# A change to a kernel

A Trainium2 kernel in raw Bass. Each change is traced through the code before it is run; then its result is given, and at the end why.

## The inputs

From the reference program:

~~~python
kernel_name = 'mk_gnn_preln_d4_gnn_r32_642b5a'
~~~

The reference program's inputs, by name, type and shape:

~~~text
x: float32 [3125, 128]
src: int32 [53125]
dst: int32 [53125]
edge_attr_128: float32 [53125, 128]
L0_gnn_W1: float32 [256, 128]
L0_gnn_b1: float32 [128]
L0_gnn_W2: float32 [128, 128]
L0_gnn_b2: float32 [128]
L1_gnn_u: float32 [32, 128]
L1_gnn_W1: float32 [256, 128]
L1_gnn_b1: float32 [128]
L1_gnn_W2: float32 [128, 128]
L1_gnn_b2: float32 [128]
L2_gnn_W1: float32 [128, 64]
L2_gnn_b1: float32 [64]
L2_gnn_W2: float32 [64, 128]
L2_gnn_b2: float32 [128]
L3_gnn_msg_w1: float32 [384, 128]
L3_gnn_msg_b1: float32 [128]
L3_gnn_msg_w2: float32 [128, 128]
L3_gnn_msg_b2: float32 [128]
L3_gnn_upd_w1: float32 [256, 128]
L3_gnn_upd_b1: float32 [128]
L3_gnn_upd_w2: float32 [128, 128]
L3_gnn_upd_b2: float32 [128]
~~~

## The kernel

This version passes the check below. Parts that the changes do not touch are left out, as marked.

~~~python
import numpy as np
import concourse.bass as bass
from concourse import mybir
from contextlib import ExitStack, contextmanager
F32 = mybir.dt.float32
I32 = mybir.dt.int32
BF16 = mybir.dt.bfloat16
F16 = mybir.dt.float16
U8 = mybir.dt.uint8
F8 = mybir.dt.float8e4
BYTES = {F32: 4, I32: 4, BF16: 2, F16: 2, U8: 1}
ALU = mybir.AluOpType
ACT = mybir.ActivationFunctionType
AX = mybir.AxisListType
P = 128
N, E, D, H2 = 3125, 53125, 128, 64
NB = -(-N // P)
NP = NB * P
NLAST = N - (NB - 1) * P
EC = -(-E // P)
# ... lines 21 to 23 left out
NK = NB + 1
G = 2
# ... lines 26 to 29 left out
SLOTS_OF = [-(-((E + NB * (g * P - 1)) // (g * P)) // BUF) * BUF for g in GS]
SLOTS = SLOTS_OF[1]
ST = -(-SLOTS // P)
RW = D + 2
BANK = 512
BANKS = -(-NP // BANK)
MB = 4
FL = 8
RING = 16
MR = 4
DG = 4
ZB = 8
# ... lines 42 to 47 stand in the diff
HBLOCKS = 16
WS = BANK // HBLOCKS
LIMIT = 16.0
CAP = 18 * P
CAP_LAST = 9 * P
FILLED = 15 * P
FILLED_LAST = 6 * P
KW = D + 1
# ... lines 56 to 62 left out
FAST, GENERAL = 0, 1
# ... lines 64 to 68 left out
WARM_PAIR = 3
WARM_SHORT = 12
LAST_BANK = 7
# ... lines 72 to 82 stand in the diff
    def at(self, n):
        return self.base.get(Signal.path, 0) + n
    def passed(self, n):
        self.base[Signal.path] = self.at(n)
@contextmanager
def path(which):
    Signal.path = which
    yield
    Signal.path = None
class Space:
    def __init__(self, flat, dt):
        self.flat, self.unit, self.used = flat, BYTES[dt], 0
# ... lines 95 to 98 left out
        first, self.used = self.used, self.used + size
# ... lines 100 to 108 left out
def banks():
    return [(k, BANK * k, min(BANK, NP - BANK * k)) for k in range(BANKS)]
def build(nc, x, src, dst, ea, l0, l1, l2, l3, out):
    ctx = ExitStack()
    with ctx:
        nc_ctx = ctx.enter_context(nc.allow_non_contiguous_dma(reason="small tables and bias columns"))
# ... lines 115 to 135 stand in the diff
            with nc.If(taken_here), path(GENERAL):
                with nc.Block(no_gpsimd_drain=True) as block:
                    @block.sync
                    def _(sp):
                        sp.sem_inc(cleared.h, 1)
                    @block.gpsimd
                    def _(pool):
                        pool.sem_inc(cleared.h, 1)
                    @block.vector
                    def _(dve):
                        dve.sem_inc(cleared.h, 1)
                    @block.scalar
                    def _(act):
                        act.sem_inc(cleared.h, 1)
                    @block.tensor
                    def _(pe):
                        pe.sem_inc(cleared.h, 1)
# ... lines 153 to 165 left out
        x_nm = sb("x_nm", [P, NB, D])
        h_t = sb("h_t", [P, NP])
        n_nm = sb("n_nm", [P, NB, D])
        n_flat = n_nm[:, :, :].rearrange("p b f -> p (b f)")
        hid_t = n_flat
        by_dst = sb("by_dst", [P, 2, NP])
        agg_dst, cnt_bc = by_dst[:, 0, :], by_dst[:, 1, :]
        agg_sum = sb("agg_sum", [P, NP])
        mean_bc = sb("mean_bc", [P, NP])
# ... lines 175 to 183 left out
        flags = sb("flags", [1, 2], I32)
# ... lines 185 to 188 left out
        iota = sb("iota", [P, P])
# ... lines 190 to 197 left out
        tail = Space(x_nm[:, :, :].rearrange("p b f -> p (b f)"), F32).take([P, (CAP - FILLED) // P * KW])
# ... lines 199 to 203 left out
        ones = sb("ones", [P, EC])
        ones_b = sb("ones_b", [P, P], BF16)
        zeros = sb("zeros", [1, BANK])
        w_l0 = sb("w_l0", [P, 2, D])
        w_l1 = sb("w_l1", [P, 2, D])
        w2_l0 = sb("w2_l0", [P, D])
        w2_l1 = sb("w2_l1", [P, D])
# ... lines 211 to 213 left out
        w2_msg = sb("w2_msg", [P, D])
        w_upd = sb("w_upd", [P, 2, D])
        w2_upd = sb("w2_upd", [P, D])
        b_cols = sb("b_cols", [P, 5])
# ... lines 218 to 223 left out
        win_f = sb("win_f", [1, PAIRS])
# ... lines 225 to 233 left out
        pair_far = grid_space.take([P, EC])
# ... lines 235 to 254 left out
        first = space.take([P, NK])
# ... lines 256 to 260 left out
        passed = space.take([P, ST, NB])
# ... lines 262 to 279 left out
        more_space = Space(agg_sum[:, :], F32)
# ... lines 281 to 283 left out
        block_of = more_space.take([P, EC])
# ... lines 285 to 291 stand in the diff
        iotas = signal("iotas")
        vec = signal("vec")
        vec2 = signal("vec2")
        turned_in = signal("turned_in")
        sums = signal("sums")
        tabs_out = signal("tabs_out")
        tabs_in = signal("tabs_in")
# ... lines 299 to 302 left out
        cleared = signal("cleared")
# ... lines 304 to 306 left out
        def stream_ones(pe, bank, times):
            for _ in range(times):
                pe.matmul(acc[:, bank * BANK:(bank + 1) * BANK].rearrange("p (a n) -> p a n", n=P), ones_b[:, :],
                          ones_b[:, :].rearrange("p (a n) -> p a n", a=1).broadcast_to([P, BANK // P, P]), start=True, stop=True)
# ... lines 311 to 330 left out
        with nc.Block() as block:
            @on(block.sync)
            def _(sp):
                def load(to, of):
                    sp.dma_start(to, of).then_inc(loaded.h, 16)
# ... lines 336 to 438 left out
            def load(to, of):
                sp.dma_start(to, of).then_inc(loaded.h, 16)
# ... lines 441 to 449 left out
        def order(which, at_start=None):
# ... lines 451 to 506 left out
                def _(pe):
                    pe.wait_ge(cnt_ready.h, cnt_ready.at(1))
                    pe.matmul(acc[:, 0:NK], lower[:, :], cnt[:, :], start=True, stop=True)
                    pe.matmul(acc[:, BANK:BANK + NK], ones[:, 0:P], cnt[:, :], start=True, stop=True).then_inc(sums.h, 1)
# ... lines 511 to 558 left out
                    def body(it, fresh, ends_here):
                        for q in range(ROWB):
                            if not fresh:
                                sp.wait_ge(rows_got[RING - ROWB + q].h, rows_got[RING - ROWB + q].at(0) + it * SC)
                            load_rows(sp, srow[:, q, :, :], q, it, ROWB, ends_here)
# ... lines 564 to 591 left out
        def place_and_count():
# ... lines 593 to 598 left out
            with nc.Block(no_gpsimd_drain=True) as block:
# ... lines 600 to 659 left out
                def _(dve):
# ... lines 661 to 689 left out
                    def collect(i):
                        first = dve.value_load(win_i[0:1, i:i + 1], min_val=0, max_val=NP - W)
# ... lines 692 to 703 left out
                    for i in range(PAIRS + 2):
# ... lines 705 to 713 left out
                        if i >= 2:
                            collect(i - 2)
                        if i % PG == 1 and g + 1 < GROUPS:
                            own_rank(g + 1)
# ... lines 718 to 724 stand in the diff
                    dve.tensor_scalar(bounds[:, 1, NB - 1:NB], iota[0:1, NB - 1:NB], float(CAP), float(CAP_LAST), ALU.mult, ALU.add).then_inc(vec.h, 1)
# ... lines 726 to 728 left out
                    dve.tensor_tensor(over[:, 1, :], bases[:, GROUPS % 2, 0:NB], bounds[:, 1, :], ALU.is_gt)
# ... lines 730 to 787 left out
        odd_all = sb("odd_all", [1, 4])
# ... lines 789 to 807 left out
        def sum_edges(which, rows_in, keep, to):
# ... lines 809 to 812 left out
            with nc.Block(no_gpsimd_drain=True) as block:
# ... lines 814 to 826 left out
                def _(dve):
                    def body(it, fresh):
# ... lines 829 to 850 left out
                def _(pe):
                    open_banks(pe)
                    def body(it):
# ... lines 854 to 873 left out
        block_in = [signal(f"block_in{q}") for q in range(LB_IN)]
# ... lines 875 to 880 stand in the diff
            dve.tensor_scalar(degree[:, :], count_nm[:, :], 1.0, None, ALU.add).then_inc(vec.h, 1)
# ... lines 882 to 887 left out
        def count_to_nodes(sp):
            sp.dma_start(cnt_dram.rearrange("(a n) -> a n", a=1), cnt_bc[0:1, :]).then_inc(tabs_out.h, 16)
# ... lines 890 to 892 left out
        def sum_blocks():
# ... lines 894 to 899 left out
            with nc.Block(no_gpsimd_drain=True) as block:
# ... lines 901 to 912 left out
                def _(dve):
                    def add_dst(b):
                        dve.wait_ge(nodes_summed.h, nodes_summed.at(last_read[b] + 1))
                        o = b % 8 * BANK
                        dve.tensor_tensor(agg_sum[:, b * P:b * P + P], acc[:, o:o + P], agg_dst[:, b * P:b * P + P], ALU.add).then_inc(agg_read.h, 1)
                    def where(r):
# ... lines 919 to 921 left out
                        if r >= LB_IN:
                            dve.wait_ge(nodes_summed.h, nodes_summed.at(r + 1 - LB_IN))
                        dve.tensor_tensor(hot_in_block[:, q, 0:k, :], iota[:, :].rearrange("p (a n) -> p a n", a=1).broadcast_to([P, k, P]),
                                          rows_in_block[:, q, 0:k, D:KW].broadcast_to([P, k, P]), ALU.is_equal).then_inc(nodes_hot.h, 1)
                    dve.tensor_scalar(src_g[:, :], keys[:, 0, :], float(NP - 1), None, ALU.min)
                    dve.tensor_scalar(pair_far[:, :], place_w[:, :], 0.0, 0.0, ALU.is_lt, ALU.add, accum_out=odd[:, 0:1]).then_inc(vec.h, 1)
# ... lines 928 to 933 stand in the diff
                        if 2 * LB_IN <= r < 2 * LB_IN + NB:
# ... lines 935 to 982 left out
            tabs_out.passed(16)
            tabs_in.passed(16)
        sum_blocks()
        with nc.Block(no_gpsimd_drain=True) as block:
            @on(block.vector)
# ... lines 988 to 994 stand in the diff
            @on(block.tensor)
# ... lines 996 to 1006 stand in the diff
                act.activation(c_row[:, :], acc[0:1, 2 * BANK:2 * BANK + D], ACT.Copy).then_inc(upd_made.h, 1)
                act.activation(w2_msg[:, :], acc[:, BANK:BANK + D], ACT.Copy).then_inc(upd_made.h, 1)
                act.wait_ge(upd_turned.h, upd_turned.at(2))
                act.activation(w2_msg[:, :], acc[:, 3 * BANK:3 * BANK + D], ACT.Copy)
        vec.passed(2)
# ... lines 1012 to 1018 stand in the diff
                    for k in range(2):
                        dve.tensor_copy(pair_i[:, :, k], keys[:, k, :])
                    dve.tensor_scalar(lower[:, :], iota[:, :], part[:, :], None, ALU.is_gt)
                    dve.tensor_copy(slot_id[:, :], slot_i[:, :])
                    dve.tensor_copy(place[:, :, :], place_i[:, :, :])
# ... lines 1024 to 1057 left out
                def _(sp):
                    sp.wait_ge(vec.h, vec.at(3))
                    sp.dma_start(cnt_dram.rearrange("(b p) -> p b", p=P), cnt_nm[:, :]).then_inc(tabs_out.h, 16)
                    sp.wait_ge(tabs_out.h, tabs_out.at(16))
                    sp.dma_start(cnt_bc, cnt_dram.partition_broadcast(P)).then_inc(tabs_in.h, 16)
                    sp.wait_ge(tabs_in.h, tabs_in.at(16))
# ... lines 1064 to 1073 left out
                def _(dve):
                    dve.tensor_tensor(agg_sum[:, :], agg_sum[:, :], agg_dst, ALU.add)
                    dve.wait_ge(tabs_in.h, tabs_in.at(16))
                    factors_from_degree(dve, 0)
                @on(block.scalar)
                def _(act):
                    act.wait_ge(vec.h, vec.at(1))
                    act.activation(root[:, :], degree[:, :], ACT.Sqrt).then_inc(rooted.h, 1)
                @on(block.sync)
                def _(sp):
                    count_to_nodes(sp)
                    nodes_in(sp)
# ... lines 1086 to 1092 left out
        first_mm = signal("first_mm")
        hidden = signal("hidden")
        second_mm = signal("second_mm")
        added = signal("added")
        cleaned = signal("cleaned")
        def in_turn(stages):
            for k in range(BANKS + max(lag for _, lag in stages)):
                for stage, lag in stages:
                    if 0 <= k - lag < BANKS:
                        stage(*banks()[k - lag])
# ... lines 1103 to 1136 left out
                def _(dve):
                    center(dve)
                @on(block.tensor)
                def _(pe):
                    for k, c, w in banks():
                        pe.wait_ge(mean_done.h, mean_done.at(k + 1))
                        turn_nodes(pe, c, k, w).then_inc(turned_out.h, 1)
                @on(block.scalar)
                def _(act):
                    for k, c, w in banks():
                        act.wait_ge(turned_out.h, turned_out.at(k + 1))
                        act.activation(h_t[:, c:c + w], acc[:, c:c + w], ACT.Relu)
# ... lines 1149 to 1151 left out
        def rows_of(bias, w):
            return b_rows[:, bias:bias + 1, :].broadcast_to([P, w // P, D])
        def dense(parts, bias, w2, row, warm, on_sync=None):
            with nc.Block(no_gpsimd_drain=True) as block:
                if on_sync is not None:
                    @on(block.sync)
                    def _(sp):
                        on_sync(sp)
                @on(block.tensor)
                def _(pe):
                    def first(k, c, w):
                        pe.wait_ge(cleaned.h, cleaned.at(k + 1))
                        if k >= 2:
                            pe.wait_ge(hidden.h, hidden.at(k - 1))
                        for i, (wt, t) in enumerate(parts):
                            last = pe.matmul(acc[:, BANK * (k % 2):BANK * (k % 2) + w], wt, t[:, c:c + w],
                                             start=i == 0, stop=i == len(parts) - 1)
                        last.then_inc(first_mm.h, 1)
                    def second(k, c, w):
# ... lines 1171 to 1186 left out
                def _(act):
# ... lines 1188 to 1191 left out
                    def hide(k, c, w):
                        act.wait_ge(first_mm.h, first_mm.at(k + 1))
                        act.activation(hid_t[:, c:c + w], acc[:, BANK * (k % 2):BANK * (k % 2) + w], ACT.Relu, bias=bias)\
                           .then_inc(hidden.h, 1)
# ... lines 1196 to 1198 left out
                def _(dve):
                    center(dve)
                    for k, c, w in banks():
# ... lines 1202 to 1206 left out
                        xb = x_nm[:, 4 * k:4 * k + w // P, :].rearrange("p b f -> p (b f)")
# ... lines 1208 to 1216 left out
        def spread_factors(sp):
            sp.dma_start(factor_dram.rearrange("k (b p) -> p k b", p=P), factors[:, :, :]).then_inc(tabs_out.h, 16)
            sp.wait_ge(tabs_out.h, tabs_out.at(16))
# ... lines 1220 to 1229 stand in the diff
        y_nm = agg_dst.rearrange("p (b f) -> p b f", f=D)[:, :, 0:H2]
        parts_space = Space(agg_sum[:, :], F32)
# ... lines 1232 to 1243 left out
        def gather_z(table):
            with nc.Block(no_gpsimd_drain=True) as block:
                @on(block.vector)
                def _(dve):
                    def body(it, fresh):
# ... lines 1249 to 1262 left out
                def _(pool):
                    def body(it, fresh):
# ... lines 1265 to 1295 left out
                def _(sp):
                    store_table(sp, z_table, z_nm)
# ... lines 1298 to 1301 left out
                def _(dve):
                    for k, c, w in banks():
                        ins = dve.tensor_copy(agg_sum[0:H2, c:c + w], acc[0:H2, c:c + w])
                    ins.then_inc(first_mm.h, 1)
                    dve.wait_ge(turned_out.h, turned_out.at(1))
                    dve.tensor_scalar(y_nm, acc[:, 0:NB * H2].rearrange("p (b f) -> p b f", f=H2), COUNT_UNIT, None, ALU.mult)
                @on(block.tensor)
                def _(pe):
                    pe.wait_ge(first_mm.h, first_mm.at(1))
                    for b in range(NB):
                        last = pe.transpose(acc[:, b * H2:b * H2 + H2], agg_sum[0:H2, b * P:b * P + P], ident[0:H2, 0:H2])
                    last.then_inc(turned_out.h, 1)
# ... lines 1314 to 1319 left out
                def _(dve):
                    dve.wait_ge(first_mm.h, first_mm.at(1))
                    dve.tensor_tensor(z_nm, acc[:, 0:NB * H2].rearrange("p (b f) -> p b f", f=H2), dinv_z, ALU.mult)
                @on(block.tensor)
                def _(pe):
                    for b in range(NB):
                        last = pe.matmul(acc[:, b * H2:b * H2 + H2], h_t[:, b * P:b * P + P], w1_g[:, :], start=True, stop=True)
                    last.then_inc(first_mm.h, 1)
# ... lines 1328 to 1331 left out
                def _(pe):
                    pe.matmul(acc[:, 0:H2], ones[0:1, 0:P], b1_row[0:1, :], start=True, stop=True).then_inc(first_mm.h, 1)
# ... lines 1334 to 1377 left out
                def _(act):
                    for k, c, w in banks():
                        act.wait_ge(turned_out.h, turned_out.at(k + 1))
                        act.activation(h_t[0:H2, c:c + w], acc[0:H2, c:c + w], ACT.Copy).then_inc(hidden.h, 1)
                    act.wait_ge(vec.h, vec.at(4))
                    act.activation(std[:, :], rstd[:, :], ACT.Sqrt).then_inc(rooted.h, 1)
# ... lines 1384 to 1437 left out
                def _(sp):
                    sp.wait_ge(p_out.h, p_out.at(BANKS))
                    store_table(sp, p_table, p_nm[:, :, :])
# ... lines 1441 to 1559 left out
                    def collect(d):
                        dve.wait_ge(summed_z.h, summed_z.at(d + 1))
                        o = sums_at(d)
                        dve.tensor_reduce(y_nm[:, d, :], acc[:, o:o + 3 * H2].rearrange("p (k f) -> p f k", f=H2), AX.X, ALU.add).then_inc(read_z.h, 1)
# ... lines 1564 to 1652 left out
        plus = signal("plus")
        cut = signal("cut")
        collected = signal("collected")
        summed = signal("summed")
        wins_ready = signal("wins_ready")
# ... lines 1658 to 1663 stand in the diff
            rows = whole.take([P, RING, G, D])
# ... lines 1665 to 1674 left out
            loops = PAIRS // RING
            T_AT, M_AT, S_AT = 0, 2 * BANK, (2 + MR) * BANK
# ... lines 1677 to 1683 left out
            def first_node(eng, n):
# ... lines 1685 to 1691 stand in the diff
                            for stage, lag in lagged:
                                if i >= lag:
                                    stage(it, i - lag, ends_here, **part)
# ... lines 1695 to 1703 stand in the diff
                            if lag > i - RING:
                                stage(loops - 1, i - lag, True, **part)
            with nc.Block(no_gpsimd_drain=True) as block:
                @on(block.sync)
                def _(sp):
# ... lines 1709 to 1723 left out
                    def window(it, q):
                        first = first_node(sp, it * RING + q)
                        sp.dma_start(q_win[:, q, :], q_table[bass.ds(first * 3, 3 * W), :]).then_inc(slot_loaded[q].h, 16)
                    def load(it, q, ends_here):
                        sp.wait_ge(made.h, made.at(q + (DG if q % DG == 0 else 1) - RING) + it * RING)
                        edges(it, q, ends_here)
                        window(it, q)
# ... lines 1731 to 1744 left out
                            edges(0, q, False)
# ... lines 1746 to 1756 stand in the diff
                    for n in range(PAIRS):
                        q = n % RING
                        if n >= RING:
                            pool.wait_ge(plus.h, plus.at(n + 1 - RING))
                        pool.sem_inc(cleared.h, 1)
# ... lines 1762 to 1766 left out
                def _(dve):
                    def windows(it, q, ends_here):
# ... lines 1769 to 1779 left out
                        w = ELAST + P if ends_here and q == RING - 1 else SLOT
                        dve.tensor_scalar(win_turned[:, q, 0:w], dst_of[:, h, q % DG * SLOT:q % DG * SLOT + w],
                                          win_nodes[:, bass.ds(n, 1)], None, ALU.is_equal).then_inc(wins_ready.h, 1)
                    def add(it, i, ends_here):
                        dve.wait_ge(made.h, made.at(i + 1) + it * RING)
# ... lines 1785 to 1792 stand in the diff
                        if not is_first(it, i - 1):
                            dve.wait_ge(collected.h, collected.at(i) + it * RING)
                        o = S_AT + i % 2 * BANK
                        dve.tensor_tensor(agg_sum[:, bass.ds(col, W)], agg_sum[:, bass.ds(col, W)], acc[:, o:o + W], ALU.add)\
                           .then_inc(collected.h, 1)
# ... lines 1798 to 1801 left out
                    def q_less_near(k, c, w):
                        dve.wait_ge(near.h, near.at(k + 1))
                        dve.tensor_tensor(by_block(agg_dst, c, w), by_block(agg_dst, c, w), part_of(0, c, w), ALU.subtract).then_inc(left.h, 1)
                    def q_less_mid(k, c, w):
                        dve.wait_ge(mid.h, mid.at(k + 1))
                        dve.tensor_tensor(part_of(2, c, w), by_block(agg_dst, c, w), part_of(1, c, w), ALU.subtract).then_inc(far.h, 1)
                    center(dve)
                    dve.memset(agg_sum[:, :], 0.0)
                    dve.wait_ge(mean_done.h, mean_done.at(BANKS))
# ... lines 1811 to 1817 stand in the diff
                        act.wait_ge(turn.h, turn.at(i + 1) + it * RING)
                        if not is_first(it, i - MR):
                            act.wait_ge(made.h, made.at(i + 1 - MR) + it * RING)
                        o = T_AT + i % 2 * BANK
                        act.activation(turned[:, i % MR, :], acc[:, o:o + G * P], ACT.Copy).then_inc(turn_out.h, 1)
                    def relu(it, i, ends_here):
                        act.wait_ge(plus.h, plus.at(i + 1) + it * RING)
# ... lines 1825 to 1830 stand in the diff
                        act.activation(n_flat[:, c:c + w], acc[:, o:o + w], ACT.Copy).then_inc(p_out.h, 1)
                    def take_near(k, c, w):
                        act.wait_ge(q_out.h, q_out.at(k + 1))
                        act.activation(part_of(0, c, w), by_block(agg_dst, c, w), ACT.Copy).then_inc(near.h, 1)
                    def take_mid(k, c, w):
                        act.wait_ge(left.h, left.at(k + 1))
                        act.activation(part_of(1, c, w), by_block(agg_dst, c, w), ACT.Copy).then_inc(mid.h, 1)
                    def u_from_psum(k, c, w):
                        act.wait_ge(u_made.h, u_made.at(k + 1))
                        o = table_bank(2 * BANKS + k)
                        act.activation(h_t[:, c:c + w], acc[:, o:o + w], ACT.Copy).then_inc(u_out.h, 1)
                    def clean(k, c, w):
                        act.wait_ge(turned_out.h, turned_out.at(k + 1))
                        o = turned_at(k)
                        act.activation(h_t[:, c:c + w], acc[:, o:o + w], ACT.Relu).then_inc(cleaned.h, 1)
                    in_turn(((clean, 0), (p_from_psum, 1)))
# ... lines 1847 to 1853 stand in the diff
                        if j == 0:
                            pe.wait_ge(slot_loaded[i].h, slot_loaded[i].at(32 + 16 * (ends_here and i == RING - 1)) + it * 32)
                            if not is_first(it, i - 2):
                                pe.wait_ge(turn_out.h, turn_out.at(i - 1) + it * RING)
                            stream_ones(pe, T_AT // BANK + i % 2, WARM_SLOT)
# ... lines 1859 to 1872 left out
                    def product(it, i, ends_here, j):
                        if j == 0:
                            pe.wait_ge(wins_ready.h, wins_ready.at(i + 1) + it * RING)
# ... lines 1876 to 1881 stand in the diff
                        if j == G - 1:
# ... lines 1883 to 1904 left out
                    for k, c, w in banks():
                        bank_read(2 * BANKS + k - TABLE_RING)
                        update_product(pe, table_bank(2 * BANKS + k), c, w).then_inc(u_made.h, 1)
                    pe.wait_ge(q_out.h, q_out.at(BANKS))
# ... lines 1909 to 1914 stand in the diff
                s.passed(BANKS)
            p_stored.passed(TABLE_PARTS)
            q_stored.passed(TABLE_PARTS)
        def sum_block_messages():
            loops = SLOTS // FL
# ... lines 1920 to 1927 left out
            T_AT, M_AT, S_AT = 0, 2 * BANK, (2 + MR) * BANK
# ... lines 1929 to 1934 left out
            def stages(eng, *lagged, parts=({},)):
                def body(it, fresh):
# ... lines 1937 to 1951 left out
            with nc.Block(no_gpsimd_drain=True) as block:
                @on(block.sync)
                def _(sp):
                    def load(it, q):
# ... lines 1956 to 2003 left out
                def _(act):
# ... lines 2005 to 2010 left out
                    def relu(it, i):
# ... lines 2012 to 2017 left out
                def _(pe):
# ... lines 2019 to 2052 left out
                    stages(pe, (turn_rows, 0), (total, 3), (product, 1), parts=[{"j": j} for j in range(G)])
# ... lines 2054 to 2118 stand in the diff
def kernel(**inputs):
# ... lines 2120 to 2133 left out
~~~

## The check

Each version is built for the chip and then run in the instruction-level simulator with its race detector on. The run must end, and the outputs must be finite and agree with the reference within bounds. A version can fail by a data race, a semaphore race, a deadlock, NaN or inf, wrong values, a read of memory that it has not written, or a refusal by the build. The simulator fills memory that was never written with NaN and refuses most reads of bytes that still belong to an earlier tile.

## Change 1, to the kernel above

~~~diff
--- before.py
+++ after.py
@@ -42,6 +42,7 @@
 MASKED = 4096.0
 EPS = 1e-5
 KC = 4
+NODES_AT = 2 * P
 W = 24
 PAIRS = EC // 2
 HW = NB * W
@@ -72,11 +73,11 @@
 WARM_EVERY = 32
 class Signal:
     path = None
-    def __init__(self, make):
-        self.make, self.on_path, self.base = make, {}, {}
+    def __init__(self, make, everywhere=False):
+        self.make, self.everywhere, self.on_path, self.base = make, everywhere, {}, {}
     @property
     def h(self):
-        branch = Signal.path is not None
+        branch = Signal.path is not None and not self.everywhere
         if branch not in self.on_path:
             self.on_path[branch] = self.make()
         return self.on_path[branch]
@@ -115,21 +116,22 @@
         def sb(name, shape, dt=F32):
             return ctx.enter_context(nc.sbuf_tensor(name, shape, dt))
         made_signals = [0]
-        def signal(name):
+        def signal(name, everywhere=False):
             def make():
                 made_signals[0] += 1
                 return ctx.enter_context(nc.semaphore(f"{name}_{made_signals[0]}"))
-            return Signal(make)
+            return Signal(make, everywhere)
         def on(register):
             def wrap(f):
                 @register
                 def _(eng):
-                    if Signal.path != FAST:
-                        f(eng)
-                    else:
-                        with eng.If(eng.value_load(flags[0:1, Signal.path:Signal.path + 1], min_val=0, max_val=1)):
-                            f(eng)
+                    f(eng)
             return wrap
+        @contextmanager
+        def when_in_windows():
+            taken_here = nc.values_load(flags[0:1, FAST:FAST + 1], min_val=0, max_val=1)
+            with nc.If(taken_here), path(FAST):
+                yield
         @contextmanager
         def general():
             taken_here = nc.values_load(flags[0:1, GENERAL:GENERAL + 1], min_val=0, max_val=1)
@@ -285,7 +287,7 @@
         win_hot = more_space.take([P, 2 * WINB, W])
         block_hot = more_space.take([P, 2, KC, NK], BF16)
         ranked_at = more_space.take([P, KC, NK])
-        odd = sb("odd", [P, 4])
+        odd = sb("odd", [P, 5])
         away = sb("away", [P, 2 * HOTB, P], BF16)
         acc = ctx.enter_context(nc.psum_tensor("acc", [P, 8 * BANK], F32))
         loaded = signal("loaded")
@@ -718,7 +720,7 @@
                         if i == 4 * ROWG * PG:
                             dve.wait_ge(tail_zero.h, tail_zero.at(32))
                             dve.memset(x_nm[:, NB - 1, :], 0.0).then_inc(vec.h, 1)
-                    dve.memset(odd[:, 3:4], 0.0)
+                    dve.memset(odd[:, 3:5], 0.0)
                     dve.tensor_scalar(bounds[:, 0, 0:NB - 1], iota[0:1, 0:NB - 1], float(CAP), float(FILLED), ALU.mult, ALU.add)
                     dve.tensor_scalar(bounds[:, 0, NB - 1:NB], iota[0:1, NB - 1:NB], float(CAP), float(FILLED_LAST), ALU.mult, ALU.add)
                     dve.tensor_scalar(bounds[:, 1, 0:NB - 1], iota[0:1, 0:NB - 1], float(CAP), float(CAP), ALU.mult, ALU.add)
@@ -875,6 +877,7 @@
         nodes_hot = signal("nodes_hot")
         nodes_summed = signal("nodes_summed")
         agg_read = signal("agg_read")
+        late = signal("late")
         def mean_and_variance(dve, b):
             dve.bn_stats(stats[:, b, :], x_nm[:, b, :]).then_inc(of_block.h, 1)
         def factors_from_degree(dve, done):
@@ -928,6 +931,12 @@
                     dve.wait_ge(vec.h, vec.at(1))
                     dve.tensor_scalar(pair_far[:, :], place_w[:, :], float(W), 0.0, ALU.is_ge, ALU.add, accum_out=odd[:, 1:2])
                     dve.tensor_reduce(odd[0:1, 3:4], over[:, :, :], AX.XY, ALU.add)
+                    dve.scalar_tensor_tensor(pair_far[0:1, 0:PAIRS - RING].rearrange("p (a n) -> p a n", n=RING),
+                                             iota[0:1, 0:PAIRS // RING - 1].rearrange("p (a n) -> p a n", n=1).broadcast_to([1, PAIRS // RING - 1, RING]), float(NODES_AT),
+                                             win_f[:, RING:PAIRS].rearrange("p (a n) -> p a n", n=RING), ALU.mult, ALU.is_gt).then_inc(late.h, 1)
+                    dve.wait_ge(late.h, late.at(1))
+                    dve.tensor_reduce(odd[0:1, 4:5], pair_far[0:1, 0:PAIRS - RING], AX.X, ALU.add).then_inc(late.h, 1)
+                    dve.wait_ge(late.h, late.at(2))
                     done = 0
                     for r in range(len(reads)):
                         where(r)
@@ -988,7 +997,7 @@
             def _(dve):
                 dve.tensor_reduce(odd[:, 2:3], excess[:, :], AX.X, ALU.add).then_inc(vec.h, 1)
                 dve.wait_ge(sums.h, sums.at(1))
-                dve.tensor_reduce(odd_all[:, 0:1], acc[0:1, 0:4], AX.X, ALU.add).then_inc(vec.h, 1)
+                dve.tensor_reduce(odd_all[:, 0:1], acc[0:1, 0:5], AX.X, ALU.add).then_inc(vec.h, 1)
                 dve.wait_ge(vec.h, vec.at(2))
                 dve.tensor_scalar(flags[:, FAST:FAST + 1], odd_all[:, 0:1], float(EP - E), None, ALU.is_equal)
                 dve.tensor_scalar(flags[:, GENERAL:GENERAL + 1], odd_all[:, 0:1], float(EP - E), None, ALU.not_equal)
@@ -996,11 +1005,11 @@
             def _(pe):
                 pe.transpose(acc[:, BANK:BANK + D], w2_msg[:, :], ident[:, :])
                 pe.matmul(acc[0:1, 2 * BANK:2 * BANK + D], b_cols[:, 4:5], w_upd[:, 1, :], start=True, stop=True).then_inc(upd_turned.h, 1)
-                stream_ones(pe, LAST_BANK, WARM_SHORT)
                 pe.wait_ge(vec.h, vec.at(1))
-                pe.matmul(acc[0:1, 0:4], ones[:, 0:1], odd[:, :], start=True, stop=True).then_inc(sums.h, 1)
+                pe.matmul(acc[0:1, 0:5], ones[:, 0:1], odd[:, :], start=True, stop=True).then_inc(sums.h, 1)
                 pe.wait_ge(upd_made.h, upd_made.at(2))
                 pe.matmul(acc[:, 3 * BANK:3 * BANK + D], w2_msg[:, :], w_upd[:, 1, :], start=True, stop=True).then_inc(upd_turned.h, 1)
+                stream_ones(pe, LAST_BANK, WARM_SHORT)
             @on(block.scalar)
             def _(act):
                 act.wait_ge(upd_turned.h, upd_turned.at(1))
@@ -1012,7 +1021,7 @@
         upd_turned.passed(2)
         upd_made.passed(2)
         sums.passed(1)
-        with general():
+        def general_sums():
             with nc.Block(no_gpsimd_drain=True) as block:
                 @on(block.vector)
                 def _(dve):
@@ -1220,10 +1229,11 @@
             sp.dma_start(mean_bc[:, :], factor_dram[0].partition_broadcast(P)).then_inc(tabs_in.h, 16)
             sp.dma_start(cnt_bc[0:1, :], factor_dram[1:2, :]).then_inc(tabs_in.h, 16)
             sp.wait_ge(tabs_in.h, tabs_in.at(32))
-        dense([(w_l0[:, 0, :], h_t), (w_l0[:, 1, :], agg_sum)], b_cols[:, 0:1], w2_l0[:, :], 0, 0, spread_factors)
-        tabs_out.passed(16)
-        tabs_in.passed(32)
-        dense([(w_l1[:, 0, :], h_t), (w_l1[:, 1, :], agg_dst)], b_cols[:, 1:2], w2_l1[:, :], 1, WARM_PAIR)
+        def two_dense():
+            dense([(w_l0[:, 0, :], h_t), (w_l0[:, 1, :], agg_sum)], b_cols[:, 0:1], w2_l0[:, :], 0, 0, spread_factors)
+            tabs_out.passed(16)
+            tabs_in.passed(32)
+            dense([(w_l1[:, 0, :], h_t), (w_l1[:, 1, :], agg_dst)], b_cols[:, 1:2], w2_l1[:, :], 1, WARM_PAIR)
         table_out = signal("table_out")
         idx_ready = signal("idx_ready")
         z_nm, z_rest = n_nm[:, :, 0:H2], n_nm[:, :, H2:2 * H2]
@@ -1658,6 +1668,9 @@
         dst_in = [signal(f"dst_in{h}") for h in range(RING // DG)]
         p_stored = signal("p_stored")
         q_stored = signal("q_stored")
+        out_done = signal("out_done", everywhere=True)
+        averaged = signal("averaged")
+        hid_sum = signal("hid_sum")
         def sum_window_messages():
             whole = Space(between[:, :, :].rearrange("p b n -> p (b n)"), U8)
             got = whole.take([P, RING, G * D])
@@ -1685,7 +1698,21 @@
                 return eng.value_load(win_i[0:1, bass.ds(n, 1)], min_val=0, max_val=NP - W)
             def is_first(it, i):
                 return isinstance(it, int) and it == 0 and i < 0
-            def steps_of(eng, *lagged, parts=({},)):
+            UPD_FIRST, UPD_SECOND, UPD_AVERAGE, UPD_HIDE = 7, 12, 8, 13
+            x_flat = x_nm[:, :, :].rearrange("p b f -> p (b f)")
+            mean_of, hid_of, hidden_of = agg_dst[:, 0:NODES_AT], agg_dst[:, NODES_AT:2 * NODES_AT], hid_t[:, 0:NODES_AT]
+            CHUNKS_HERE = loops - 2
+            LAST_AT = CHUNKS_HERE * NODES_AT
+            LAST = (NP - LAST_AT) // P
+            def nodes_at(it, i, which):
+                if i != which or isinstance(it, int) and it < 2:
+                    return None
+                return bass.ds(it * NODES_AT - 2 * NODES_AT, NODES_AT)
+            def done_at(signal, it):
+                return it + signal.at(0) - 1
+            def update_bank(i):
+                return M_AT + i % MR * BANK + G * D
+            def steps_of(eng, *lagged, parts=({},), tail=None):
                 def body(it, fresh, ends_here):
                     for i in range(RING):
                         for part in parts:
@@ -1695,9 +1722,14 @@
                                 elif not fresh:
                                     stage(it - 1, i - lag + RING, False, **part)
                 body(0, True, False)
-                with eng.Fori(1, loops - 1) as it:
+                body(1, False, False)
+                body(2, False, False)
+                with eng.Fori(3, loops - 1) as it:
                     body(it, False, False)
                 body(loops - 1, False, True)
+                if tail is not None:
+                    tail()
+                    return
                 for i in range(RING, RING + max(lag for _, lag in lagged)):
                     for part in parts:
                         for stage, lag in lagged:
@@ -1746,11 +1778,26 @@
                     sp.wait_ge(q_stored.h, q_stored.at(TABLE_PARTS))
                     for q in range(RING):
                         window(0, q)
-                    with sp.Fori(1, loops - 1) as it:
+                    def store(c):
+                        sp.wait_ge(added.h, c + added.at(1))
+                        sp.dma_start(out[bass.ds(c * NODES_AT, NODES_AT), :].rearrange("(b p) f -> p b f", p=P),
+                                     x_flat[:, bass.ds(c * NODES_AT, NODES_AT)].rearrange("p (b f) -> p b f", f=D)).then_inc(out_done.h, 16)
+                    with sp.Fori(1, 4) as it:
                         for q in range(RING):
                             load(it, q, False)
+                    with sp.Fori(4, loops - 1) as it:
+                        store(it - 4)
+                        for q in range(RING):
+                            load(it, q, False)
+                    store(loops - 5)
                     for q in range(RING):
                         load(loops - 1, q, True)
+                    for c in range(loops - 4, CHUNKS_HERE):
+                        store(c)
+                    sp.wait_ge(added.h, added.at(CHUNKS_HERE + LAST - 1))
+                    sp.dma_start(out[LAST_AT:(NB - 1) * P, :].rearrange("(b p) f -> p b f", p=P), x_nm[:, LAST_AT // P:NB - 1, :]).then_inc(out_done.h, 16)
+                    sp.wait_ge(added.h, added.at(CHUNKS_HERE + LAST))
+                    sp.dma_start(out[(NB - 1) * P:N, :], x_nm[0:NLAST, NB - 1, :]).then_inc(out_done.h, 16)
                 @on(block.gpsimd)
                 def _(pool):
                     pool.wait_ge(p_stored.h, p_stored.at(TABLE_PARTS))
@@ -1785,8 +1832,42 @@
                         dve.wait_ge(rows_got[i].h, rows_got[i].at(16 * G) + it * (16 * G))
                         if not is_first(it, i - MR):
                             dve.wait_ge(cut.h, cut.at(i + 1 - MR) + it * RING)
+                        nodes = nodes_at(it, i, UPD_FIRST)
+                        if nodes is not None:
+                            dve.tensor_tensor(hid_of, h_t[:, nodes], acc[:, update_bank(i):update_bank(i) + NODES_AT], ALU.add).then_inc(hid_sum.h, 1)
+                        nodes = nodes_at(it, i, UPD_SECOND)
+                        if nodes is not None:
+                            dve.tensor_tensor(x_flat[:, nodes], x_flat[:, nodes], acc[:, update_bank(i):update_bank(i) + NODES_AT], ALU.add).then_inc(added.h, 1)
                         o = M_AT + i % MR * BANK
                         dve.tensor_tensor(msg[:, i % MR, :], acc[:, o:o + G * D], got[:, i, :], ALU.add).then_inc(plus.h, 1)
+                    def average(it, i, ends_here):
+                        nodes = nodes_at(it, i, UPD_AVERAGE)
+                        if nodes is not None:
+                            dve.wait_ge(collected.h, it * RING + collected.at(UPD_AVERAGE + 1 - 9))
+                            dve.tensor_tensor(mean_of, agg_sum[:, nodes], mean_bc[:, nodes], ALU.mult).then_inc(averaged.h, 1)
+                    def last_of_pairs():
+                        it = loops - 1
+                        for i in range(RING - 4, RING - 1):
+                            add(it, i, True)
+                            collect(it, i - 5, True)
+                        for i in range(RING - 6, RING - 2):
+                            collect(it, i, True)
+                        add(it, RING - 1, True)
+                        collect(it, RING - 2, True)
+                        collect(it, RING - 1, True)
+                    def last_nodes():
+                        dve.wait_ge(collected.h, collected.at(PAIRS))
+                        for b in range(LAST):
+                            c = LAST_AT + b * P
+                            dve.tensor_tensor(agg_dst[:, c:c + P], agg_sum[:, c:c + P], mean_bc[:, c:c + P], ALU.mult).then_inc(averaged.h, 1)
+                        for b in range(LAST):
+                            c, o = LAST_AT + b * P, M_AT + b * BANK
+                            dve.wait_ge(first_mm.h, first_mm.at(b + 1))
+                            dve.tensor_tensor(h_t[:, c:c + P], h_t[:, c:c + P], acc[:, o:o + P], ALU.add).then_inc(hid_sum.h, 1)
+                        for b in range(LAST):
+                            c, o = LAST_AT + b * P, M_AT + b * BANK
+                            dve.wait_ge(second_mm.h, second_mm.at(b + 1))
+                            dve.tensor_tensor(x_flat[:, c:c + P], x_flat[:, c:c + P], acc[:, o:o + P], ALU.add).then_inc(added.h, 1)
                     def collect(it, i, ends_here):
                         col = first_node(dve, it * RING + i)
                         dve.wait_ge(summed.h, summed.at(i + 1) + it * RING)
@@ -1811,7 +1892,8 @@
                     add_update_bias(dve)
                     in_turn(((q_whole, 0), (q_less_near, 1), (q_less_mid, 2)))
                     dve.wait_ge(q_stored.h, q_stored.at(TABLE_PARTS))
-                    steps_of(dve, (windows, 0), (add, 4), (collect, 9))
+                    steps_of(dve, (windows, 0), (add, 4), (collect, 9), (average, 0), tail=last_of_pairs)
+                    last_nodes()
                 @on(block.scalar)
                 def _(act):
                     def out_of_psum(it, i, ends_here):
@@ -1825,6 +1907,10 @@
                         if not is_first(it, i - MR):
                             act.wait_ge(summed.h, summed.at(i + 1 - MR) + it * RING)
                         act.activation(relued[:, i % MR, :, :].rearrange("p j f -> p (j f)"), msg[:, i % MR, :], ACT.Relu).then_inc(cut.h, 1)
+                    def hide(it, i, ends_here):
+                        if nodes_at(it, i, UPD_HIDE) is not None:
+                            act.wait_ge(hid_sum.h, done_at(hid_sum, it))
+                            act.activation(hidden_of, hid_of, ACT.Relu, bias=b_cols[:, 3:4]).then_inc(hidden.h, 1)
                     def p_from_psum(k, c, w):
                         act.wait_ge(p_made.h, p_made.at(k + 1))
                         o = table_bank(k)
@@ -1847,7 +1933,11 @@
                     in_turn(((take_near, 0), (take_mid, 1)))
                     in_turn(((u_from_psum, 0),))
                     act.wait_ge(q_stored.h, q_stored.at(TABLE_PARTS))
-                    steps_of(act, (out_of_psum, 0), (relu, 6))
+                    steps_of(act, (out_of_psum, 0), (relu, 6), (hide, 0))
+                    for b in range(LAST):
+                        c = LAST_AT + b * P
+                        act.wait_ge(hid_sum.h, hid_sum.at(CHUNKS_HERE + b + 1))
+                        act.activation(hid_t[:, c:c + P], h_t[:, c:c + P], ACT.Relu, bias=b_cols[:, 3:4]).then_inc(hidden.h, 1)
                 @on(block.tensor)
                 def _(pe):
                     def turn_rows(it, i, ends_here, j):
@@ -1876,6 +1966,13 @@
                             pe.wait_ge(turn_out.h, turn_out.at(i + 1) + it * RING)
                             if not is_first(it, i - MR):
                                 pe.wait_ge(plus.h, plus.at(i + 1 - MR) + it * RING)
+                        if j == 0 and nodes_at(it, i, UPD_FIRST) is not None:
+                            pe.wait_ge(averaged.h, done_at(averaged, it))
+                            pe.matmul(acc[:, update_bank(i):update_bank(i) + NODES_AT], w2_msg[:, :], mean_of, start=True, stop=True)
+                        if j == 0 and nodes_at(it, i, UPD_SECOND) is not None:
+                            pe.wait_ge(hidden.h, done_at(hidden, it))
+                            for b in range(NODES_AT // P):
+                                pe.matmul(acc[:, update_bank(i) + b * P:update_bank(i) + b * P + P], hidden_of[:, b * P:b * P + P], w2_upd[:, :], start=True, stop=True)
                         o = M_AT + i % MR * BANK + j * P
                         pe.matmul(acc[:, o:o + P], win_turned[:, i, j * P:(j + 1) * P], q_win[:, i, :], start=True, stop=False)
                         last = pe.matmul(acc[:, o:o + P], turned[:, i % MR, j * P:(j + 1) * P], w_msg[:, 2, :], start=False, stop=True)
@@ -1909,6 +2006,15 @@
                     pe.wait_ge(u_out.h, u_out.at(BANKS))
                     stream_ones(pe, T_AT // BANK, WARM_UP)
                     steps_of(pe, (turn_rows, 0), (total, 8), (product, 2), parts=[{"j": j} for j in range(G)])
+                    pe.wait_ge(plus.h, plus.at(PAIRS))
+                    for b in range(LAST):
+                        c, o = LAST_AT + b * P, M_AT + b * BANK
+                        pe.wait_ge(averaged.h, averaged.at(CHUNKS_HERE + b + 1))
+                        pe.matmul(acc[:, o:o + P], w2_msg[:, :], agg_dst[:, c:c + P], start=True, stop=True).then_inc(first_mm.h, 1)
+                    for b in range(LAST):
+                        c, o = LAST_AT + b * P, M_AT + b * BANK
+                        pe.wait_ge(hidden.h, hidden.at(CHUNKS_HERE + b + 1))
+                        pe.matmul(acc[:, o:o + P], hid_t[:, c:c + P], w2_upd[:, :], start=True, stop=True).then_inc(second_mm.h, 1)
             for s in (turn, turn_out, made, plus, cut, summed, wins_ready, collected):
                 s.passed(PAIRS)
             for s in (p_made, p_out, q_made, q_out, u_made, u_out, near, left, mid, far, mean_done, turned_out, cleaned):
@@ -2054,65 +2160,69 @@
             steps = loops * FL
             for s in (turn, turn_out, made, plus, cut, summed, hot_ready, idx_ready, collected):
                 s.passed(steps)
-        with path(FAST):
+        def store_x(sp):
+            for c in range(0, NP // NODES_AT):
+                sp.wait_ge(added.h, added.at(c // 2 + 1))
+                sp.dma_start(out[c * NODES_AT:(c + 1) * NODES_AT, :].rearrange("(b p) f -> p b f", p=P), x_nm[:, 2 * c:2 * c + 2, :]).then_inc(out_done.h, 16)
+            sp.wait_ge(added.h, added.at(BANKS))
+            sp.dma_start(out[(NB - 1) * P:N, :], x_nm[0:NLAST, NB - 1, :]).then_inc(out_done.h, 16)
+        def update():
+            with nc.Block(no_gpsimd_drain=True) as block:
+                @on(block.vector)
+                def _(dve):
+                    def average(k, c, w):
+                        dve.tensor_tensor(agg_dst[:, c:c + w], agg_sum[:, c:c + w], mean_bc[:, c:c + w], ALU.mult).then_inc(averaged.h, 1)
+                    def add_nodes(k, c, w):
+                        dve.wait_ge(first_mm.h, first_mm.at(k + 1))
+                        o = BANK * (k % 4)
+                        dve.tensor_tensor(h_t[:, c:c + w], h_t[:, c:c + w], acc[:, o:o + w], ALU.add).then_inc(hid_sum.h, 1)
+                    def add_x(k, c, w):
+                        dve.wait_ge(second_mm.h, second_mm.at(k + 1))
+                        o = BANK * (4 + k % 3)
+                        xb = x_nm[:, 4 * k:4 * k + w // P, :].rearrange("p b f -> p (b f)")
+                        dve.tensor_tensor(xb, xb, acc[:, o:o + w], ALU.add).then_inc(added.h, 1)
+                    in_turn(((average, 0), (add_nodes, 1), (add_x, 3)))
+                @on(block.scalar)
+                def _(act):
+                    for k, c, w in banks():
+                        act.wait_ge(hid_sum.h, hid_sum.at(k + 1))
+                        act.activation(hid_t[:, c:c + w], h_t[:, c:c + w], ACT.Relu, bias=b_cols[:, 3:4]).then_inc(hidden.h, 1)
+                @on(block.tensor)
+                def _(pe):
+                    def first(k, c, w):
+                        pe.wait_ge(averaged.h, averaged.at(k + 1))
+                        if k >= 4:
+                            pe.wait_ge(hid_sum.h, hid_sum.at(k - 3))
+                        o = BANK * (k % 4)
+                        pe.matmul(acc[:, o:o + w], w2_msg[:, :], agg_dst[:, c:c + w], start=True, stop=True).then_inc(first_mm.h, 1)
+                    def second(k, c, w):
+                        pe.wait_ge(hidden.h, hidden.at(k + 1))
+                        if k >= 3:
+                            pe.wait_ge(added.h, added.at(k - 2))
+                        o = BANK * (4 + k % 3)
+                        for b in range(w // P):
+                            last = pe.matmul(acc[:, o + b * P:o + b * P + P], hid_t[:, c + b * P:c + b * P + P], w2_upd[:, :], start=True, stop=True)
+                        last.then_inc(second_mm.h, 1)
+                    stream_ones(pe, LAST_BANK, WARM_PAIR)
+                    in_turn(((first, 0), (second, 2)))
+                @on(block.sync)
+                def _(sp):
+                    store_x(sp)
+        with when_in_windows():
+            two_dense()
             convolve_by_counts()
             sum_window_messages()
         with general():
+            general_sums()
+            two_dense()
             convolve_by_gather()
             node_tables()
             sum_block_messages()
-        out_done = signal("out_done")
-        def store_x(sp):
-            for k, c, w in banks():
-                sp.wait_ge(added.h, added.at(k + 1))
-                if k < BANKS - 1:
-                    sp.dma_start(out[c:c + w, :].rearrange("(b p) f -> p b f", p=P), x_nm[:, 4 * k:4 * k + 4, :]).then_inc(out_done.h, 16)
-                else:
-                    sp.dma_start(out[c:N, :], x_nm[0:NLAST, NB - 1, :]).then_inc(out_done.h, 16)
-            sp.wait_ge(out_done.h, out_done.at(16 * BANKS))
-        averaged = signal("averaged")
-        hid_sum = signal("hid_sum")
+            update()
         with nc.Block(no_gpsimd_drain=True) as block:
-            @on(block.vector)
-            def _(dve):
-                def average(k, c, w):
-                    dve.tensor_tensor(agg_dst[:, c:c + w], agg_sum[:, c:c + w], mean_bc[:, c:c + w], ALU.mult).then_inc(averaged.h, 1)
-                def add_nodes(k, c, w):
-                    dve.wait_ge(first_mm.h, first_mm.at(k + 1))
-                    o = BANK * (k % 4)
-                    dve.tensor_tensor(h_t[:, c:c + w], h_t[:, c:c + w], acc[:, o:o + w], ALU.add).then_inc(hid_sum.h, 1)
-                def add_x(k, c, w):
-                    dve.wait_ge(second_mm.h, second_mm.at(k + 1))
-                    o = BANK * (4 + k % 3)
-                    xb = x_nm[:, 4 * k:4 * k + w // P, :].rearrange("p b f -> p (b f)")
-                    dve.tensor_tensor(xb, xb, acc[:, o:o + w], ALU.add).then_inc(added.h, 1)
-                in_turn(((average, 0), (add_nodes, 1), (add_x, 3)))
-            @on(block.scalar)
-            def _(act):
-                for k, c, w in banks():
-                    act.wait_ge(hid_sum.h, hid_sum.at(k + 1))
-                    act.activation(hid_t[:, c:c + w], h_t[:, c:c + w], ACT.Relu, bias=b_cols[:, 3:4]).then_inc(hidden.h, 1)
-            @on(block.tensor)
-            def _(pe):
-                def first(k, c, w):
-                    pe.wait_ge(averaged.h, averaged.at(k + 1))
-                    if k >= 4:
-                        pe.wait_ge(hid_sum.h, hid_sum.at(k - 3))
-                    o = BANK * (k % 4)
-                    pe.matmul(acc[:, o:o + w], w2_msg[:, :], agg_dst[:, c:c + w], start=True, stop=True).then_inc(first_mm.h, 1)
-                def second(k, c, w):
-                    pe.wait_ge(hidden.h, hidden.at(k + 1))
-                    if k >= 3:
-                        pe.wait_ge(added.h, added.at(k - 2))
-                    o = BANK * (4 + k % 3)
-                    for b in range(w // P):
-                        last = pe.matmul(acc[:, o + b * P:o + b * P + P], hid_t[:, c + b * P:c + b * P + P], w2_upd[:, :], start=True, stop=True)
-                    last.then_inc(second_mm.h, 1)
-                stream_ones(pe, LAST_BANK, WARM_PAIR)
-                in_turn(((first, 0), (second, 2)))
             @on(block.sync)
             def _(sp):
-                store_x(sp)
+                sp.wait_ge(out_done.h, out_done.at(16 * (NP // NODES_AT + 1)))
 _INS = ["x", "src", "dst", "edge_attr_128"] + [f"L0_gnn_{n}" for n in ("W1", "b1", "W2", "b2")] \
     + [f"L1_gnn_{n}" for n in ("W1", "b1", "W2", "b2")] + [f"L2_gnn_{n}" for n in ("W1", "b1", "W2", "b2")] \
     + [f"L3_gnn_{a}_{n}" for a in ("msg", "upd") for n in ("w1", "b1", "w2", "b2")]
~~~

### Trace

1. Hunks in order.
- `NODES_AT` = 256.
- `Signal` gains `everywhere`. `on` loses its per-engine If, and `when_in_windows` puts one If around the whole fast path.
- `odd` grows from 4 to 5 columns, and the memset covers 3:5.
- Semaphore `late`, plus two DVE instructions on `pair_far`, `iota`, `win_f` and `odd[0:1, 4:5]`.
- The flag matmul and reduce take 5 columns, and `stream_ones` moves later in that PE block.
- `general_sums` and `two_dense` become functions, and `two_dense` is called in each branch.
- `out_done` (everywhere), `averaged` and `hid_sum` are created before the message functions.
- `sum_window_messages` takes in the node update: halves 256..511 of the M banks, `agg_dst[:, 0:512]`, `hid_t[:, 0:256]`, stores on SP, and tails on DVE, ACT, PE.
- `update`/`store_x` serve the general branch. The last block only waits `out_done`.

2. Constants. NP = 3200, EC = 416, PAIRS = 208, loops = 13, CHUNKS_HERE = 11, LAST_AT = 2816, LAST = 3 and BANKS = 7. Chunks come from it = 2..12, that is 11 chunks of 256 nodes ending at 2816, and three blocks remain up to 3200.

3. The new flag. The views are [1, 12, 16]: `iota[0:1, 0:12]` broadcast, and `win_f[:, 16:208]` = 192 = 12·16. Pair iteration k+1 is counted late if k·256 > its window start. So on the fast path a window of iteration `it` starts at or above 256·(it-1). The update in iteration `it` takes nodes up to 256·(it-1), which no window of `it` or later touches. With about 15 nodes per pair, iteration 12 starts near 2891 against 2816. If it did not hold, the general branch would run.

4. Does the read of `pair_far` wait for its write? `late.at(1)` stands between them. Is the write itself ordered after the preceding `tensor_scalar(pair_far...)`? That is write after write on one engine, with `tensor_reduce(odd[0:1, 3:4]...)` between and no wait. The earlier pair of writes to `pair_far` does have a `vec` wait, so the question is real. The Trainium skill's VectorE page describes a pipeline flush after each DVE op and warns only about a read after write, which one intervening DVE op also removes. Here the later write follows an intervening op and no stale value is read. Final bytes are those of the later instruction on a strict FIFO engine. This remains the one doubtful spot, since a checker may be stricter than the chip.

5. `odd` bytes. Column 4 is zeroed for 128 partitions in `place_and_count`, then row 0 is written. The matmul of `odd[:, :]` gives 5 columns, and `acc[0:1, 0:5]` is read after `sums`. `stream_ones` writes bank 7, which nobody in this block reads. Closed.

6. Path bookkeeping. Both branches share semaphores, but only one branch runs, and `base` is kept per path. `out_done` lives on one semaphore. Fast stores: it = 4..11 gives chunks 0..7, then 8, then 9 and 10, then two more, 13 in all. General: 12 + 1 = 13. The last wait is 16·(12+1) = 208. It matches.
`hidden` and `first_mm` are also used by `dense`; where its `passed` calls stand is left out. Whether names assigned in the body of `general_sums` are used later is left out too.

7. Loop trips. `body(1)` calls `add(0, 12)` and `body(2)` calls `add(1, 12)`; `nodes_at` returns None for both. Average(2, 8) writes chunk 0. In the loop at it = 3, `add(it-1, 12)` gives (it-1)·256 - 512 = 0, chunk 0. Middle trip it = 7: average takes 1280..1535. At it = 12, chunk 10 ends at 2816, and its second add is in `last_of_pairs` with i = 12.

8. Average at DVE step 8 waits `collected` ≥ it·16. Stage order puts `collect(it-1, 15)` just before it in the same step, so the wait can be met. PE `product(it, 7)` runs at step 9 and waits `averaged` = it-1. DVE `add(it, 7)` at step 11 waits `made`, whose increment follows the update matmul on PE. ACT `hide` at step 13 waits `hid_sum` = it-1. PE `product(it, 12)` at step 14 waits `hidden`. Every producer step precedes its consumer, and ACT step 13 needs only PE step 13. No cycle.

9. PSUM. i = 7 uses M bank 3, i = 12 M bank 0, columns 256..511, while messages use 0..255. Does the update matmul meet a DVE read of the same bank? It stands after `pe.wait_ge(plus.h, plus.at(i + 1 - MR)...)`, so the former reader is done. On the DVE side, the update sum is read before the `plus` instruction and after `made`. Its `start=True` clears the bank's bits before the message group opens, so no open sum is cut.

10. Reuse across iterations. `mean_of` is rewritten after DVE has seen `made` for pair 7, which covers PE's read. `hid_of` is rewritten after `made` for pair 12, which follows `hidden`, so ACT's read is done. ACT rewrites `hidden_of` after it has waited `plus` of pair 12, later than PE's read. `hid_t` was `p_nm`'s bytes, and ACT, which writes them in the loop, waits on the table stores first. Whether a ring buffer lies in `agg_dst` or `n_flat` is in left-out lines; the printed `rows` and `got` come from `between`.

11. DVE tail. `body(12)` ends with add 11 and collect 6. The tail does add 12 with collect 7, 13 with 8, 14 with 9, then collects 10..13, add 15, collects 14 and 15. PE after its loop does total 8, product 14, total 9, product 15, total 10 onward. Total 9 needs collect 7, already issued. Total 13 needs `relu(13)`, from add 13, and collect 11. Product 15 needs add 11. Add 15 waits for nothing that DVE still owes. No hang.

12. Last three blocks. PE waits `plus.at(208)` and writes M banks 0..2. `averaged` reaches 14, and `hid_sum` and `hidden` use 11+b+1. The second matmul into bank b waits `hidden`, which follows DVE's read of that bank. `added` reaches 14; SP waits 13 for blocks 22 and 23, then 14 for the 53 last rows.

13. SP. `store(it-4)` waits `added` ≥ it-3, which DVE raises in step 0 of iteration it-1, whose loads SP has issued already. No cycle with the `made` waits in `load`.

14. Weighing. Printed counts, banks and waits agree. The riskiest new access is the update matmul in the spare half of an M bank, closed by the `plus` wait before it. What is left is the `pair_far` overwrite without a wait and the unseen `passed` calls and aliases. A pass is the likelier result; a data race is the first alternative.

Verdict before the run: it passes the check (chance of passing: 64 in 100).

### Result

The version failed with a data race.

~~~text
RaceCondition: Single-core race (core 0)
WRITE(mean_bc) without proper synchronization with prior op WRITE(mean_bc) which is DVE instruction #1340, but this WRITE is only synchronized with DVE instructions through #1339.
Prior Instruction I-13229 : DVE TensorScalarPtr wait:S[vec_2]>=18 out=[dt.float32@mean_bc_set+1248:[[3200, 128], [1, 416]], dt.float32@odd_set+1:[[5, 128], [1, 1]]] in=[dt.float32@place_w_set:[[416, 128], [1, 416]], 24, 0] op0=AluOpType.is_ge reverse0=False op1=AluOpType.add reverse1=False apply_transpose=False is_tensor_scalar_addr=False is_scalar_tensor_tensor=False is_tensor_tensor_scan=False negate_second_output=False 
Current Instruction I-13231 : DVE TensorScalarPtr out=[dt.float32@mean_bc_set+1248:[[3200, 1], [1, 192]]] in=[dt.float32@iota_set:[[128, 1], [1, 12], [0, 16]], 256, dt.float32@win_f_set+16:[[208, 1], [1, 192]]] op0=AluOpType.mult reverse0=False op1=AluOpType.is_gt reverse1=False apply_transpose=False is_tensor_scalar_addr=False is_scalar_tensor_tensor=True is_tensor_tensor_scan=False negate_second_output=False  update:S[late_44]++1
~~~

## Trying a fix

Step 4 left this doubt open. Instruction #1340 is the `ALU.is_ge` write of `pair_far`, which lies in `mean_bc`; the `scalar_tensor_tensor` write is synchronized only through #1339, the `vec` wait. A repair needs #1340's own increment and a wait before the overwrite.

~~~diff
--- before.py
+++ after.py
@@ -930,12 +930,13 @@
                     dve.tensor_scalar(pair_far[:, :], place_w[:, :], 0.0, 0.0, ALU.is_lt, ALU.add, accum_out=odd[:, 0:1]).then_inc(vec.h, 1)
                     dve.wait_ge(vec.h, vec.at(1))
-                    dve.tensor_scalar(pair_far[:, :], place_w[:, :], float(W), 0.0, ALU.is_ge, ALU.add, accum_out=odd[:, 1:2])
+                    dve.tensor_scalar(pair_far[:, :], place_w[:, :], float(W), 0.0, ALU.is_ge, ALU.add, accum_out=odd[:, 1:2]).then_inc(late.h, 1)
                     dve.tensor_reduce(odd[0:1, 3:4], over[:, :, :], AX.XY, ALU.add)
+                    dve.wait_ge(late.h, late.at(1))
                     dve.scalar_tensor_tensor(pair_far[0:1, 0:PAIRS - RING].rearrange("p (a n) -> p a n", n=RING),
                                              iota[0:1, 0:PAIRS // RING - 1].rearrange("p (a n) -> p a n", n=1).broadcast_to([1, PAIRS // RING - 1, RING]), float(NODES_AT),
                                              win_f[:, RING:PAIRS].rearrange("p (a n) -> p a n", n=RING), ALU.mult, ALU.is_gt).then_inc(late.h, 1)
-                    dve.wait_ge(late.h, late.at(1))
+                    dve.wait_ge(late.h, late.at(2))
                     dve.tensor_reduce(odd[0:1, 4:5], pair_far[0:1, 0:PAIRS - RING], AX.X, ALU.add).then_inc(late.h, 1)
-                    dve.wait_ge(late.h, late.at(2))
+                    dve.wait_ge(late.h, late.at(3))
                     done = 0
                     for r in range(len(reads)):
~~~

The overwrite of `pair_far` now follows a wait on the write before it, and `late` counts 1, 2, 3 in program order, so the two later waits still name their own producers. No `vec` count moves. The risk left is a second fault further on, in the node update inside the window loop or in the left-out aliases and `passed` calls, which this stop hid. The waits printed there close, so a pass is likelier. Chance of passing: 76 in 100.

The patched version passed the check.

The run confirms that the missing order between those two `pair_far` writes was the fault the check stopped on, and the check found no second one behind it in that run; the patched version was not run on a chip. The patch cures the fault with one increment and one wait, and the `late` counts become 1, 2, 3. The `tensor_reduce` into `odd[0:1, 3:4]` can still run before the wait. Nothing of the change is given up. That a repair needs #1340's own increment was too strict: the message counts DVE instructions "through #1339", so a wait on an increment of the `tensor_reduce` behind #1340 would likely cover it as well, though that was not run.

## Why change 1 failed

The deciding rule is in the message: a DVE write over an earlier write of the same bytes needs synchronization, on one engine too. The `tensor_reduce` into `odd[0:1, 3:4]` between the two is no wait. Before the change the `ALU.is_ge` write was the last printed write of `pair_far` in this block, and the version without an increment on it passed the check.

Harm on a chip is unclear: the Trainium skill (VectorE: DVE Perf Modes) denies that the flush is a data-visibility fence, and its measurements at that place are of read after write, while this pair is write after write.

The trace in hindsight. Step 4 reached the exact pair and asked the right question, left it as a doubtful spot, and leaned to the wrong answer. It argued "Final bytes are those of the later instruction on a strict FIFO engine" and leaned on the intervening `tensor_reduce`. FIFO gives issue order, and the same VectorE page says the flush is no fence and that a next op which is not held starts earlier. The page's remark about one intervening op is a measurement for read after write; step 4 stretched it to write after write, though it allowed that a checker may be stricter than the chip.

The printed code showed the pattern to follow: the two older writes of `pair_far` are separated by `.then_inc(vec.h, 1)` and `dve.wait_ge(vec.h, vec.at(1))`.

Step 14 then ranked this missing wait below a pass, and named the update matmul, not this overwrite, as the riskiest new access. The counts in steps 2, 6, 7 and 13 hold.

To carry over. When an added DVE instruction writes a scratch buffer again, check that a wait or an explicit drain before it covers the last write of those bytes, also where that write is on DVE itself; an unrelated instruction in between, without either, does not count for the race detector.
